# A change to a kernel

A Trainium2 kernel in raw Bass. Each change is traced through the code before it is run; then its result is given, and at the end why.

## The inputs

From the reference program:

~~~python
kernel_name = 'mk_prb_d2_jaxref_r8_c8ced8'
~~~

The reference program's inputs, by name, type and shape:

~~~text
L0_attn_x: float32 [2, 512, 256]
L0_attn_Wq: float32 [256, 128]
L0_attn_Wk: float32 [256, 128]
L0_attn_Wkg1: float32 [256, 16]
L0_attn_Wkg2: float32 [16, 128]
L0_attn_bkg2: float32 [128]
L0_attn_Wv: float32 [256, 256]
L0_attn_Wg: float32 [256, 256]
L0_attn_bg: float32 [256]
L0_attn_Wo: float32 [256, 256]
L0_attn_ln1_w: float32 [256]
L0_attn_ln2_w: float32 [256]
L0_attn_W1: float32 [256, 704]
L0_attn_W3: float32 [256, 704]
L0_attn_W2: float32 [704, 256]
L0_ffn_w_gate_up: float32 [2048, 256]
L0_ffn_w_proj: float32 [256, 1024]
L1_attn_w_qkv: float32 [256, 768]
L1_attn_b_qkv: float32 [768]
L1_attn_w_out: float32 [256, 256]
L1_attn_b_out: float32 [256]
L1_ffn_Wq: float32 [256, 256]
L1_ffn_Wk: float32 [256, 256]
L1_ffn_Wv: float32 [256, 256]
L1_ffn_Wo: float32 [256, 256]
L1_ffn_w_ln1: float32 [256]
L1_ffn_w_ln2: float32 [256]
L1_ffn_Wr: float32 [8, 256]
L1_ffn_Wg: float32 [8, 512, 256]
L1_ffn_Wu: float32 [8, 512, 256]
L1_ffn_Wd: float32 [8, 256, 512]
~~~

## The kernel

This version passes the check below. Parts that the changes do not touch are left out, as marked.

~~~python
import math
import numpy as np
import concourse.bass as bass
from concourse import mybir
from concourse.alu_op_type import AluOpType as ALU
F32 = mybir.dt.float32
F32R = mybir.dt.float32r
BF16 = mybir.dt.bfloat16
I32 = mybir.dt.int32
U32 = mybir.dt.uint32
ACT = mybir.ActivationFunctionType
AX = mybir.AxisListType
P = 128
D = 256
KC = D // P
CH = 512
NC = 2
TPC = CH // P
NT = NC * TPC
H = 16
HD = D // H
KD = 8
FF_STEPS = 8
# ... lines 24 to 28 left out
EPS = 1e-5
EPS_F32 = float(np.finfo(np.float32).eps)
RSQRT_SEED = float(0x5F3759DF)
NEG = -1.0e30
# ... lines 33 to 39 stand in the diff
    out, at = [], 0
    for name, n in SEGMENTS:
# ... lines 42 to 46 left out
JOBS = jobs()
# ... lines 48 to 51 left out
NYS = 4
EARLY = 3
# ... lines 54 to 60 stand in the diff
    def tick(self, key):
        self.n += 1
        known = self.order.setdefault(key, self.n)
        assert known == self.n, (key, known, self.n)
        return self.sem, 1
    def upto(self, key):
        return self.sem, self.order.get(key, 1)
def build(nc, orders, w_pack, t_pack, c_pack, r_pack, e_pack, vec_pack, bias_pack, x_in, out):
    from contextlib import ExitStack
    ctx = ExitStack()
    with ctx:
        tallies = {}
        def tally(name):
            tallies[name] = Tally(ctx.enter_context(nc.semaphore(name)), orders.setdefault(name, {}))
            return tallies[name]
# ... lines 76 to 89 left out
        ident = sb("ident", [P], F32)
        rope = sb("rope", [TPC, 8], F32)
        iota8 = sb("iota8", [8], F32)
        one = sb("one", [2], F32)
        maskf = sb("maskf", [P], F32)
        identb = sb("identb", [P], BF16)
        maskb = sb("maskb", [P], BF16)
        vec = sb("vec", [16], F32)
        bias = sb("bias", [1280], F32)
        X = sb("X", [NT, D], F32)
        rows = sb("rows", [NT, ROW], F32)
        XN = rows[:, :, 0:D]
        xa_at = cursor[0]
        XA = sb("XA", [NT, D], F32)
        xt_at = cursor[0]
        XTh = sb("XTh", [KC, NC * CH], F32R)
        XTl = sb("XTl", [KC, NC * CH], F32R)
        x1_at = cursor[0]
        X1h = sb("X1h", [KC, NC * CH], F32R)
        X1l = sb("X1l", [KC, NC * CH], F32R)
        NSTG = 3
# ... lines 111 to 113 left out
        hm = sb("hm", [3, CH], F32)
# ... lines 115 to 117 left out
        mv = sb("mv", [TPC, 2], F32)
        small = sb("small", [12, 64], F32)
# ... lines 120 to 124 left out
        def plan(items, start):
            o, made = start, {}
            for name, shape, dt in items:
                made[name] = at(name, shape, dt, o)
                o += size(shape, dt)
                assert o <= limit, (name, o, limit)
            return made, o
# ... lines 132 to 135 left out
        m1, _ = plan([("w1h", [2, SWH], F32R), ("w1l", [2, SWH], F32R), ("w3h", [2, SWH], F32R),
                      ("w3l", [2, SWH], F32R)], ffw_at)
        qka_at = o
        m2, o = plan([("QT", [NC * CH], F32), ("KT", [NC * CH], F32), ("AT", [NC * CH], F32)], o)
        m3, _ = plan([("w2h", [6, D], F32R), ("w2l", [6, D], F32R)], qka_at)
# ... lines 141 to 144 left out
        o_w_at = proj_w_at + 15 * 1024
        m4, o = plan(names0 + [("sel", [4, P], F32R), ("selt", [15 * H], F32), ("KGh", [CH], F32R), ("KGl", [CH], F32R),
# ... lines 147 to 154 stand in the diff
        for s in range(2):
            q, o = plan([(f"Qs{s}", [H, CH], BF16), (f"Ks{s}", [H, CH], BF16)], slot_at[s])
            stacks.append((q[f"Qs{s}"], q[f"Ks{s}"]))
        qkv_w, _ = plan([("qkv0h", [2 * 768], F32R), ("qkv0l", [2 * 768], F32R), ("qkv1h", [2 * 768], F32R),
# ... lines 159 to 167 left out
        l1a, _ = plan([("P3", [2, 3, 4, CH], BF16)], o)
        l1c, o2 = plan([("qkt", [3, CH], F32), ("rr", [2, CH], F32), ("rt", [2, 4, 4, 8], F32), ("P3c", [4, CH], BF16)], mlp_at)
        p3x, _ = plan([("P3x", [2, 4, CH], BF16)], xa_at)
        wo_w, _ = plan([("wo0h", [512], F32R), ("wo0l", [512], F32R), ("wo1h", [512], F32R), ("wo1l", [512], F32R),
                        ("wrh", [256], F32R), ("wrl", [256], F32R)], x1_at)
# ... lines 173 to 176 left out
        def flat(t):
            a = t[:]
            return a if len(a.shape) == 2 else a.rearrange("p a b -> p (a b)")
        moe, _ = plan([("wall", [NE * EW], F32)], region + 4608)
        m, _ = plan([("xga", [XGA, ROW], F32)], region + 103424)
# ... lines 182 to 190 left out
        m, _ = plan([("yt", [2, NT, D], F32)], region + 4608)
        moe.update(m)
        m, _ = plan([("ys", [NYS, D], F32)], xa_at)
        moe.update(m)
        m, _ = plan([("A3h", [KC, CH], F32R), ("A3l", [KC, CH], F32R)], region + 4608)
# ... lines 196 to 214 left out
        Wh, Wl = {}, {}
# ... lines 216 to 225 left out
        banks = [ctx.enter_context(nc.psum_tensor(f"bank{i}", [P, CH], F32)) for i in range(8)]
        pieces = nc.dram_tensor("pieces", [4, 4, 3, P, CH], BF16).ap()
        results = nc.dram_tensor("results", [(2 * NT + BLOCKS) * P, D], F32).ap()
        sorted_rows = nc.dram_tensor("sorted_rows", [BLOCKS * P, ROW], F32).ap()
# ... lines 230 to 246 left out
        act_chain = tally("act_chain")
        pool_chain = tally("pool_chain")
# ... lines 249 to 254 stand in the diff
        dproj = tally("projection_taken")
        decay = tally("decay_ready")
# ... lines 257 to 264 stand in the diff
        qs = tally("gla_readout")
        red = tally("gla_reduced")
# ... lines 267 to 294 left out
        setup = tally("constants_cast")
# ... lines 296 to 316 left out
        FF = [s for c in range(NC) for s in steps_of(("ff", c))]
        SWS = [s for c in range(NC) for s in steps_of(("sw", c))]
        LAG = 2
# ... lines 320 to 322 left out
        def tile(u):
            a, c = branch(PN[u // TPC])
# ... lines 325 to 382 stand in the diff
            if later_w is not None:
                for k_ in (2 * (i - later_w), 2 * (i - later_w) + 1):
                    if 0 <= k_ < 6:
                        ORDER.append(("w", ("w1", "w3")[k_ // 3], k_ % 3))
# ... lines 387 to 427 left out
        after = {}
# ... lines 429 to 466 left out
        last = [x for k in sorted(after) if k >= N_HEADS for x in after[k]]
# ... lines 468 to 501 left out
        def stack(sp, n, half, j):
            h0, h1 = 8 * half, 8 * half + 8
            Q, K = stacks[n % 2]
            for dst, blk, (row, part, parts) in ((K, 2, STACK_K[j]), (Q, 0, STACK_Q[2 * j]), (Q, 0, STACK_Q[2 * j + 1])):
                src = pieces[n, blk + half, part:part + parts].rearrange("c (r h) t -> (c r) h t", h=8)
                sp.dma_start(dst[row:row + HD * parts, h0:h1, :], src).then_inc(s_stack[n % 2][half], 16)
        @block.sync
# ... lines 509 to 515 stand in the diff
                o += n
            sp.dma_start(vec[:], vec_pack).then_inc(s_const, 16)
            sp.dma_start(bias[:], bias_pack).then_inc(s_const, 16)
            sp.dma_start(X[:, TPC:NT, :], x_in[1].rearrange("(t p) d -> p t d", p=P)).then_inc(s_x[1], 16)
            def load(j):
                if j >= NSTG:
                    sp.wait_ge(*w_split.upto(j - NSTG))
                _n, _c, m, src = JOBS[j]
                sp.dma_start(stg[:, j % NSTG, 0:m], w_pack[:, src:src + m]).then_inc(s_stg[j % NSTG], 16)
# ... lines 525 to 531 stand in the diff
                sp.dma_start(L0["wf"][:, i % 2, :], t_pack[:, p * CH:(p + 1) * CH]).then_inc(s_wf[i % 2], 16)
            for j in range(n0, LAST_JOB["qkv0"] + 1):
# ... lines 534 to 614 left out
        def _(pe):
# ... lines 616 to 619 left out
            def claim(b, who, key):
                if b in held:
                    pe.wait_ge(*held[b][0].upto(held[b][1]))
                held[b] = (who, key)
            def transposes(b, rows, n=TPC):
                for t in range(n):
                    last = nc.tensor.transpose(banks[b][:, t * P:(t + 1) * P], rows(t), ident[:])
                return last
            def product(outap, terms, start=True, stop=True, **kw):
                n = len(terms)
                for i, (a, b_) in enumerate(terms):
                    last = nc.tensor.matmul(outap, a, b_, start=start and i == 0, stop=stop and i == n - 1, **kw)
                return last
            def feature(b, w, n, col, M, xh, xl, c):
                h_, l_ = wv(Wh[w], n), wv(Wl[w], n)
                cs = slice(c * CH, (c + 1) * CH)
# ... lines 636 to 640 left out
            def token(outap, w, n, col, N, xh, xl, t, **kw):
                h_, l_ = wv(Wh[w], n), wv(Wl[w], n)
                ts = slice(t * P, (t + 1) * P)
                terms = []
                for k in range(KC):
                    terms += [(xh[:, k, ts], h_[:, k, col:col + N]), (xh[:, k, ts], l_[:, k, col:col + N]),
                              (xl[:, k, ts], h_[:, k, col:col + N])]
                return product(outap, terms, **kw)
# ... lines 649 to 707 stand in the diff
                for b, gate, who in ((gb, True, sgr), (ub, False, hmr)):
                    claim(b, who, s)
                    key = ("gate" if gate else "up", s)
                    cs = slice(c * CH, (c + 1) * CH)
                    if kind == "ff":
                        if c == 0:
                            pe.wait_ge(*t_put.upto(m // 2 + (0 if gate else 4)))
                        col = (0 if gate else 1024) + m * P
# ... lines 716 to 719 left out
            def mlp_out(s, yb):
# ... lines 721 to 727 left out
                M = SW[m] if kind == "sw" else P
# ... lines 729 to 747 left out
                    last = nc.tensor.matmul(banks[4][:, t:t + 1], L0["acc"][:, c, t * P:(t + 1) * P], one[:, 0:1],
                                            start=t == 0, stop=True, skip_group_check=True)
# ... lines 750 to 768 left out
                nc.tensor.matmul(banks[d % 2][:], L0["sel"][:, v % 4, :], L0["VT"][:, d // 8 * 2 + v // 4, cs], start=True, stop=True)\
# ... lines 770 to 778 left out
                    last = nc.tensor.matmul(banks[2][32 * j:32 * j + 32, :], L0["selt"][:, o:o + 32], readout(i),
                                            start=g % 2 == 0, stop=g % 2 == 1, skip_group_check=True)
# ... lines 781 to 894 left out
            def block_out(i):
# ... lines 896 to 899 left out
                w0 = place_of[i] + 2 * KC * EI
                product(banks[b][:, 0:D], [(moe["hT"][:, i % 2, m * P:(m + 1) * P], wall[:, bass.ds(w0 + m * D, D)])
                                           for m in range(EI // P)])\
                    .then_inc(*mm.tick(("dn", i)))
# ... lines 904 to 910 stand in the diff
                    if it[1] == 0:
                        pe.wait_ge(*setup.upto("sel"))
# ... lines 913 to 1009 left out
                    nc.tensor.matmul(banks[7][:, 0:NE * NT], ones_m, L1["before"][:], start=False, stop=True,
                                     skip_group_check=True)
# ... lines 1012 to 1025 left out
        def _(act):
            def link(ins):
                ins.then_inc(*act_chain.tick(act_chain.n))
                act.wait_ge(*act_chain.upto(act_chain.n - 1))
            def high(dst, b, key, scale=None, M=P):
                act.wait_ge(*mm.upto(key))
                src = banks[b][0:M, :]
                if scale is None:
                    ins = nc.scalar.copy(dst, src)
                else:
                    ins = nc.scalar.activation(dst, src, ACT.Copy, scale=scale)
                ins.then_inc(*hi.tick(key))
            act.wait_ge(s_const, CONSTS)
            def project(c, j):
                cs = slice(c * CH, (c + 1) * CH)
# ... lines 1041 to 1068 stand in the diff
                act.wait_ge(*mm.upto(("gate", s)))
                if s >= 2:
                    act.wait_ge(*hmr.upto(s - 2))
                nc.scalar.activation(sg[0:M, s % 2, :], banks[gb][0:M, :], ACT.Silu).then_inc(*sgr.tick(s))
            def mlp_high(s):
                (kind, c), m, n = steps[s]
                M = SW[m] if kind == "sw" else P
# ... lines 1076 to 1114 left out
                    act.wait_ge(*mm.upto(("st", g, i_)))
                    nc.scalar.activation(pt[:, g % 4, lo_:lo_ + w], banks[b][:, 0:w], ACT.Exp).then_inc(*ex.tick((g, i_)))
# ... lines 1117 to 1128 stand in the diff
                    act.wait_ge(*dproj.upto(("z", it[1])))
                    link(nc.scalar.activation(hm[:, 1, :], hm[:, 0, :], ACT.Abs))
                    nc.scalar.activation(hm[:, 1, :], hm[:, 1, :], ACT.Exp, scale=-1.0).then_inc(*decay.tick(("e", it[1])))
                elif op == "e1":
                    act.wait_ge(*dproj.upto(("e1", it[1])))
                    nc.scalar.activation(hm[:, 1, :], hm[:, 1, :], ACT.Ln).then_inc(*decay.tick(("ln", it[1])))
                elif op == "sp":
                    c = it[1]
                    act.wait_ge(*dproj.upto(("sp", c)))
                    nc.scalar.activation(L0["AT"][:, c * CH:(c + 1) * CH], hm[:, 1, :], ACT.Exp, scale=-1.0 / 16)\
                        .then_inc(*decay.tick(("a", c)))
                elif op == "silug":
                    _, c, pr = it
                    act.wait_ge(*dproj.upto(("g", c, pr)))
                    v = XA[:, c * TPC + 2 * pr:c * TPC + 2 * pr + 2, :]
# ... lines 1144 to 1151 stand in the diff
                    mlp_high(it[1])
                elif op == "ot":
# ... lines 1154 to 1157 left out
                    nc.scalar.copy(L0["OT"][:, half, :], banks[2][:]).then_inc(*ot_copied.tick((c, half)))
# ... lines 1159 to 1161 left out
                elif op in ("got", "xat"):
                    _, c, k = it
                    high(X1h[:, k, c * CH:(c + 1) * CH], spare(c, k), (op, 0, c, k),
                         scale=None if op == "got" else vec[:, 2 + k:3 + k])
# ... lines 1166 to 1245 left out
        def _(dve):
            def tell(ins):
                ins.then_inc(*dve_chain.tick(dve_chain.n))
            def told():
                dve.wait_ge(*dve_chain.upto(dve_chain.n - 1))
            def link(ins):
                tell(ins)
                told()
            def rsqrt_guess(y_, v, n, tmp):
# ... lines 1255 to 1266 stand in the diff
            def stats(src, c):
                for t in range(TPC):
                    tell(nc.vector.bn_stats(st6[:, t, :], src[:, c * TPC + t, :]))
                told()
# ... lines 1271 to 1282 stand in the diff
                for v, dst, r in (rows if layer == 1 else rows[::-1]):
                    for t in range(TPC):
                        g = c * TPC + t
                        ins = nc.vector.tensor_scalar(dst[:, g, :], X[:, g, :], mv[:, t, 0:1], r[:, t:t + 1], ALU.subtract, ALU.mult)
                        if t < TPC - 1:
                            tell(ins)
                    ins.then_inc(*xn_ready.tick((layer, c, v)))
                for v in ("xt", "x1"):
                    dve.wait_ge(*xn_ready.upto((layer, c, v)))
            def low(dst, b, hi_t, key, scale=None):
                dve.wait_ge(*hi.upto(key))
                if scale is None:
                    ins = nc.vector.tensor_tensor(dst, banks[b][:], hi_t.bitcast(F32), ALU.subtract)
                else:
                    ins = nc.vector.scalar_tensor_tensor(dst, banks[b][:], scale, hi_t.bitcast(F32), ALU.mult, ALU.subtract)
                ins.then_inc(*lo.tick(key))
# ... lines 1299 to 1344 stand in the diff
                    if p < 8:
                        dst, n = L0["wgu"][:, :, 2 * p * P:(2 * p + 2) * P], 2 * P
# ... lines 1347 to 1353 stand in the diff
                M = SW[m] if kind == "sw" else P
                dve.wait_ge(*mm.upto(("up", s)))
# ... lines 1356 to 1368 left out
                nc.vector.tensor_scalar(v, banks[4][:, 0:TPC], 1.0 / 1024, EPS_F32, ALU.mult, ALU.add).then_inc(*dproj.tick(("ss", c)))
# ... lines 1370 to 1381 left out
                nc.vector.tensor_tensor(banks[i % 2][:], L0["KT"][:, c * CH:(c + 1) * CH], banks[i % 2][:], ALU.mult)\
# ... lines 1383 to 1573 left out
                nc.vector.tensor_tensor(before, upto_, both, ALU.subtract).then_inc(*mixed.tick("before"))
# ... lines 1575 to 1593 left out
                    tell(nc.vector.tensor_reduce(L1["slot"][:, j, :], L1["place"][:, j].rearrange("p e t -> p t e"), AX.X, ALU.add))
                told()
                nc.vector.tensor_copy(L1["slot_i"][:], L1["slot"][:]).then_inc(*placed.tick("rank"))
            def place_owners():
# ... lines 1598 to 1617 left out
                nc.vector.tensor_copy(small[:, 9, 0:1], w_rows[:, 0:1]).then_inc(*placed.tick("owner"))
            for it in ORDER:
# ... lines 1620 to 1643 stand in the diff
                    nc.vector.tensor_scalar(hm[:, 1, :], hm[:, 1, :], 1.0, None, ALU.add).then_inc(*dproj.tick(("e1", it[1])))
                elif op == "sp":
                    dve.wait_ge(*dproj.upto(("neg", it[1])))
                    dve.wait_ge(*decay.upto(("ln", it[1])))
                    nc.vector.tensor_tensor(hm[:, 1, :], hm[:, 1, :], hm[:, 2, :], ALU.add).then_inc(*dproj.tick(("sp", it[1])))
                elif op == "scan":
# ... lines 1650 to 1656 stand in the diff
                elif op == "ss":
                    ff_out(it[1])
# ... lines 1659 to 1664 left out
                elif op in ("got", "xat"):
                    _, c, k = it
                    cs = slice(c * CH, (c + 1) * CH)
                    low(X1l[:, k, cs], spare(c, k), X1h[:, k, cs], (op, 0, c, k),
                        scale=None if op == "got" else vec[:, 2 + k:3 + k])
# ... lines 1670 to 1774 left out
        def _(pool):
            def split_job(j):
# ... lines 1777 to 1779 left out
                src = stg[:, j % NSTG, 0:m]
                nc.gpsimd.tensor_scalar(h_, src, 1.0, 0.0, ALU.mult, ALU.add).then_inc(*pool_chain.tick(pool_chain.n))
                pool.wait_ge(*pool_chain.upto(pool_chain.n - 1))
                nc.gpsimd.tensor_tensor(l_, src, h_.bitcast(F32), ALU.subtract).then_inc(*w_split.tick(j))
            def seg(name):
# ... lines 1785 to 1792 stand in the diff
                if kind == "sw":
                    pool.wait_ge(*ahr.upto(s))
                    nc.gpsimd.tensor_tensor(al[0:M, s % 3, :], hm[0:M, s % 3, :], ah[0:M, s % 3, :].bitcast(F32),
                                            ALU.subtract).then_inc(*alr.tick(s))
                else:
                    pool.wait_ge(*sqr.upto(s))
                    if m == 0:
                        ins = nc.gpsimd.tensor_scalar(L0["acc"][:, c, :], L0["sq"][:, 0, :], 1.0, 0.0, ALU.mult, ALU.add)
                    else:
                        pool.wait_ge(*accr.upto(s - 1))
                        ins = nc.gpsimd.tensor_tensor(L0["acc"][:, c, :], L0["acc"][:, c, :], L0["sq"][:, 0, :], ALU.add)
# ... lines 1804 to 1811 left out
                nc.gpsimd.tensor_tensor(readout(i), L0["QT"][:, c * CH:(c + 1) * CH], L0["S"][:, i % 2, :],
                                        ALU.mult).then_inc(*qs.tick(i))
            def rotate(u):
# ... lines 1815 to 1818 left out
                for dst, src, w in ((rt[:, 0], qv[:, :, 0:4], wide(0, 4)), (rt[:, 1, :, 0:2], qv[:, :, 2:4], wide(4, 2)),
                                    (rt[:, 1, :, 2:4], qv[:, :, 0:2], wide(6, 2))):
                    nc.gpsimd.tensor_tensor(dst, src, w, ALU.mult).then_inc(*pool_chain.tick(pool_chain.n))
                pool.wait_ge(*pool_chain.upto(pool_chain.n - 1))
                nc.gpsimd.tensor_tensor(qv[:, :, 0:4], rt[:, 0], rt[:, 1], ALU.add).then_inc(*rotated.tick(("qkt", u)))
                pool.wait_ge(*rotated.upto(("qkt", u)))
# ... lines 1825 to 1831 stand in the diff
                elif op == "w":
                    if it[1] == "w2":
                        pool.wait_ge(*red.upto(N_GLA // 4 - 1))
                    elif it[1] in ("w1", "w3"):
                        pool.wait_ge(*y.upto(FF[-1]))
                    elif it[1] in ("wo0", "wo1", "wr"):
                        pool.wait_ge(*mm.upto(("v", N_TILES // 2 - 1)))
                    else:
                        pool.wait_ge(*mm.upto(("st", 3 * H - 1, 2)))
# ... lines 1841 to 1902 left out
def pack_inputs(inp):
    f = {k: np.asarray(v) for k, v in inp.items()}
    def rows(w, n=None):
        K, N = w.shape
# ... lines 1907 to 1930 left out
    pr = f["L0_ffn_w_proj"].reshape(2, P, 2, 4, P).transpose(4, 0, 2, 3, 1).reshape(P, -1)
    t_pack = np.concatenate([gu, pr], 1)
    vec = np.zeros((P, 16), np.float32)
# ... lines 1934 to 1941 left out
def constants(ln2):
    ident = np.eye(P, dtype=np.float32)
    r = np.arange(P)
    sel = (r[:, None, None] % 64 == (np.arange(4)[None, :, None] * H + (r // KD)[None, None, :])).astype(np.float32)
    selt = np.zeros((P, 15 * H), np.float32)
    selt[r, 7 * H + r // KD] = 1
    pos = (np.arange(TPC)[None, :] * P + r[:, None]).astype(np.float32)
    inv = (1.0 / np.float32(10000.0) ** (np.arange(0, 4, 2, dtype=np.float32) / 4)).astype(np.float32)
    ang = (pos[:, :, None] * inv).astype(np.float32)
    co, si = np.cos(ang), np.sin(ang)
    rope = np.concatenate([co, co, -si, si], 2).astype(np.float32)
# ... lines 1953 to 1959 stand in the diff
             "blocks": np.broadcast_to(np.arange(BLOCKS), (P, BLOCKS)), "ln2": np.broadcast_to(ln2, (P, D))}
    r_pack = np.concatenate([route[n] for n, _ in ROUTE], 1).astype(np.float32)
    return c_pack, r_pack
def kernel(**inputs):
    import concourse.bacc as _bacc
    from concourse.bass_utils import run_bass_kernel_spmd as _run
    w_pack, t_pack, e_pack, vec, bias = pack_inputs(inputs)
# ... lines 1967 to 1982 left out
~~~

## The check

Each version is built for the chip and then run in the instruction-level simulator with its race detector on. The run must end, and the outputs must be finite and agree with the reference within bounds. A version can fail by a data race, a semaphore race, a deadlock, NaN or inf, wrong values, a read of memory that it has not written, or a refusal by the build. The simulator fills memory that was never written with NaN and refuses most reads of bytes that still belong to an earlier tile.

## Change 1, to the kernel above

~~~diff
--- before.py
+++ after.py
@@ -33,7 +33,7 @@
 STACK_Q = [(0, 0, 1), (16, 0, 1), (32, 0, 1), (48, 1, 1), (64, 1, 1), (80, 2, 1)]
 STACK_K = [(0, 0, 3), (48, 0, 2), (80, 0, 1)]
 STG = 512
-SEGMENTS = [("kg1", 2 * P), ("q", 2 * P), ("k", 2 * P), ("v", 2 * D), ("g", 2 * D), ("kg2", P), ("o", 2 * D),
+SEGMENTS = [("kg1", 2 * P), ("q", 2 * P), ("k", 2 * P), ("kg2", P), ("v", 2 * D), ("g", 2 * D), ("o", 2 * D),
             ("w1", 2 * SWH), ("w3", 2 * SWH), ("w2", 6 * D), ("qkv1", 2 * 768), ("qkv0", 2 * 768),
             ("wo1", 2 * D), ("wr", 2 * P), ("wo0", 2 * D)]
 def jobs():
@@ -54,7 +54,7 @@
 XGA = 11
 XG_PARTS = [(0, NC * CH // P), (NC * CH // P, NC * CH // P + XGA), (NC * CH // P + XGA, BLOCKS)]
 ROUTE = [("tri", P), ("ones", P), ("carry", NE * NT), ("blocks", BLOCKS), ("ln2", D)]
-CONST = [("ident", P), ("sel", 4 * P), ("selt", 15 * H), ("rope", TPC * 8), ("iota", 8), ("one", 2), ("mask", P), ("grp", 3 * P)]
+CONST = [("ident", P), ("sel", 4 * P), ("selt", 15 * H), ("rope", TPC * 8), ("iota", 8), ("one", 2), ("mask", P), ("grp", 2 * P)]
 class Tally:
     def __init__(self, sem, order):
         self.sem, self.order, self.n = sem, order, 0
@@ -147,8 +147,8 @@
                       ("sq", [1, CH], F32), ("acc", [2, CH], F32)], o)
         m5, o1 = plan([("OT", [2, CH], F32), ("otok", [TPC, D], F32), ("cen", [TPC, D], F32)], proj_w_at)
         assert o1 <= o_w_at
-        m6, o2 = plan([("wf", [2, CH], F32), ("ab", [2, CH], BF16), ("sgn", [2, CH], BF16), ("scl", [2, CH], BF16),
-                       ("tern", [2, CH], BF16), ("over", [2, CH], BF16), ("grp", [3, P], BF16)], o)
+        m6, o2 = plan([("wf", [2, CH], F32), ("ab", [4, CH], BF16), ("sgn", [4, CH], BF16), ("scl", [2, CH], BF16),
+                       ("tern", [2, CH], BF16), ("over", [2, CH], BF16), ("grp", [2, P], BF16)], o)
         L0 = {**r0, **m0, **m1, **m2, **m3, **m4, **m5, **m6}
         slot_at = [region + 50176, region]
         stacks = []
@@ -249,6 +249,7 @@
         mm = tally("products_done")
         w_split = tally("weights_split")
         xn_ready = tally("normed_ready")
+        factors = tally("norm_factors")
         hi = tally("high_parts")
         lo = tally("low_parts")
         proj = tally("projection_copied")
@@ -257,8 +258,8 @@
         sgl = tally("silu_g_ready")
         t_abs = tally("ternary_abs")
         t_scl = tally("ternary_scale")
-        t_sgn = tally("ternary_signs_kept")
-        t_over = tally("ternary_excess")
+        t_sgn = tally("ternary_digits")
+        t_over = tally("ternary_difference")
         t_put = tally("ternary_stored")
         ug = tally("gla_update")
         sc = tally("gla_state")
@@ -325,58 +326,64 @@
             return a, c, c * TPC + u % TPC
         PIECES = [0, 4, 8, 10, 1, 5, 2, 6, 9, 11, 3, 7]
         N_GLA = NC * H
-        V_BANK, G_BANK = 4, 6
-        def x_bank(v, k):
-            return k if v == "xt" else (2, 4)[k]
+        def x_bank(c, v, k):
+            if c == 0:
+                return (2 if v == "x1" else 6) + k
+            return 4 + k if v == "x1" else 3
+        def p_bank(c, j):
+            return ((0, 1, 2, 4, 5, 6, 7, 3), (4, 5, 5, 4, 5, 4, 5, 4))[c][j]
         VALUE = [0, 2, 4, 6, 1, 3, 5, 7]
         def readout(i):
             return L0["QS"][:, i % 8, :] if i % 8 < 2 else QSX[:, i % 8 - 2, :]
-        ff_slot = {2 + int(1.5 * s): s for s in FF}
+        ff_slot = {6 + int(1.5 * s): s for s in FF}
         later = {10: [("ot", 0, 0)], 18: [("ot", 0, 1)], 34: [("ot", 1, 1)]}
         GN = [("otok", 0, 0), ("otok", 0, 1), ("gn", 0, 0), ("gn", 0, 1), ("gn", 0, 2), ("got", 0, 0), ("got", 0, 1),
               ("wo", 0, 0), ("wo", 0, 1), ("rms", 0, 0), ("xat", 0, 0), ("xat", 0, 1)]
         for x, at_ in zip(GN, [19, 20, 21, 24, 24, 25, 26, 27, 28, 30, 32, 33]):
             later.setdefault(at_, []).append(x)
         later.setdefault(26, []).append(("ot", 1, 0))
-        def stages(slot, *which):
-            return [("tern", PIECES[slot], w) for w in which] if slot < len(PIECES) else []
+        def tern(slot, stage):
+            return [("tern", PIECES[slot], stage)] if 0 <= slot < len(PIECES) else []
         def begin(slot):
-            return [("ternA", PIECES[slot])] if slot < len(PIECES) else []
-        T_AHEAD = 3
+            return [("ternA", PIECES[slot])] if 0 <= slot < len(PIECES) else []
+        AHEAD = 0
         pj = lambda c, *js: [("proj", c, j) for j in js]
-        ORDER = [("norm", 0, 0), ("norm", 0, 1), ("tr", 0), ("norm", 1, 0), ("norm", 1, 1), ("cast",)] + pj(0, 0, 1, 2, 3, 4, 5, 6, 7)
-        ORDER += [("tr", 1)] + begin(0) + [("z", 0)] + pj(1, 0) + stages(0, 0) + pj(1, 1, 2) + [("e1", 0)] + stages(0, 1) + begin(1)
-        ORDER += pj(1, 3) + stages(0, 2) + pj(1, 4) + stages(0, 3) + [("sp", 0)] + stages(1, 0) + pj(1, 5) + begin(2) + stages(1, 1)
-        ORDER += pj(1, 6) + stages(1, 2) + pj(1, 7) + [("z", 1)] + stages(1, 3) + stages(2, 0) + [("e1", 1)] + stages(2, 1, 2, 3)
-        later[0] = [("sp", 1)]
+        low_at = lambda c, *js: [("low", c, j) for j in js]
+        tr = lambda c, v, *ks: [("tr", c, v, k) for k in ks]
+        ORDER = [("norm", 0, 0), ("norm", 0, 1)] + tr(0, "x1", 0, 1) + [("norm", 1, "stat")] + pj(0, 0) + [("cast",)] + pj(0, 1, 2, 7)
+        ORDER += [("z", 0), ("norm", 1, "guess")] + pj(0, 3) + [("e1", 0), ("norm", 1, "newton")] + low_at(0, 3) + pj(0, 4)
+        ORDER += [("sp", 0)] + low_at(0, 4) + [("norm", 1, 1)] + pj(0, 5, 6) + begin(0)
+        second = {0: tr(1, "x1", 0, 1) + low_at(0, 5), 1: pj(1, 0, 1) + low_at(0, 6), 2: pj(1, 7) + [("z", 1)] + pj(1, 2),
+                  3: pj(1, 3) + [("e1", 1)] + tr(0, "xt", 0), 4: low_at(1, 3) + [("sp", 1)] + pj(1, 4) + tr(0, "xt", 1),
+                  5: low_at(1, 4) + pj(1, 5, 6) + low_at(1, 5, 6), 15: tr(1, "xt", 0), 16: tr(1, "xt", 1)}
         for c in range(NC):
             for pr in range(2):
-                later[2 + 2 * c + pr] = [("silug", c, pr)]
+                later.setdefault(6 + 2 * c + pr, []).append(("silug", c, pr))
         last_in = later_w = None
         for i in range(N_GLA + 4):
-            p = i + T_AHEAD
-            ORDER += begin(p) + stages(p, 0)
+            p = i + AHEAD
+            ORDER += tern(p - 2, 2)
             for op, stage in (("rep", 0), ("upd", 1)):
                 if 0 <= i - stage < N_GLA:
                     ORDER.append((op, i - stage))
-            ORDER += stages(p, 1)
+            ORDER += tern(p - 1, 1)
             for op, stage in (("scan", 1), ("read", 2)):
                 if 0 <= i - stage < N_GLA:
                     ORDER.append((op, i - stage))
-            ORDER += stages(p, 2)
             if last_in is not None:
                 ORDER.append(("hm", last_in))
                 last_in = None
+            ORDER += second.get(i, [])
             if 0 <= i - 3 < N_GLA and (i - 3) % 4 == 3:
                 ORDER.append(("red", (i - 3) // 4))
-            ORDER += stages(p, 3)
             if i in ff_slot:
                 last_in = ff_slot[i]
                 ORDER.append(("in", last_in))
-                if last_in >= LAG:
-                    ORDER.append(("out", last_in - LAG))
-                    if (last_in - LAG) % FF_STEPS == FF_STEPS - 1:
-                        ORDER.append(("ss", (last_in - LAG) // FF_STEPS))
+            ORDER += tern(p, 0) + begin(p + 1)
+            if i in ff_slot and last_in >= LAG:
+                ORDER.append(("out", last_in - LAG))
+                if (last_in - LAG) % FF_STEPS == FF_STEPS - 1:
+                    ORDER.append(("ss", (last_in - LAG) // FF_STEPS))
             if i - 1 in ff_slot and ff_slot[i - 1] == FF[-1]:
                 ORDER += [("out", s) for s in FF[-LAG:]] + [("ss", NC - 1)]
                 later_w = i + 1
@@ -509,7 +516,7 @@
         def _(sp):
             sp.dma_start(X[:, 0:TPC, :], x_in[0].rearrange("(t p) d -> p t d", p=P)).then_inc(s_x[0], 16)
             o = 0
-            for (name, n), t in zip(CONST, (ident, L0["wf"], L0["selt"], rope, iota8, one, maskf, L0["acc"])):
+            for (name, n), t in zip(CONST, (ident, L0["acc"], L0["selt"], rope, iota8, one, maskf, L0["sq"])):
                 src = c_pack[:, o:o + n]
                 dst = flat(t)[:, 0:n]
                 sp.dma_start(dst, src).then_inc(s_const, 16)
@@ -525,7 +532,6 @@
             n0 = LAST_JOB["o"] + 1
             for j in range(n0):
                 load(j)
-            sp.wait_ge(*setup.upto("sel"))
             for i, p in enumerate(PIECES):
                 if i >= 2:
                     sp.wait_ge(*t_abs.upto((PIECES[i - 2], 1)))
@@ -649,59 +655,53 @@
             def wait_w(name):
                 pe.wait_ge(*w_split.upto(LAST_JOB[name]))
             pe.wait_ge(s_const, CONSTS)
-            def rows_to_features(c):
-                for v, src in (("x1", XA), ("xt", XN)):
-                    pe.wait_ge(*xn_ready.upto((0, c, v)))
-                    for k in range(KC):
-                        b = x_bank(v, k)
-                        key = (v, 0, c, k)
-                        claim(b, lo, key)
-                        transposes(b, lambda t: src[:, c * TPC + t, k * P:(k + 1) * P]).then_inc(*mm.tick(key))
+            def rows_to_features(c, v, k):
+                src = XA if v == "x1" else XN
+                pe.wait_ge(*xn_ready.upto((0, c, v)))
+                b, key = x_bank(c, v, k), (v, 0, c, k)
+                claim(b, lo, key)
+                transposes(b, lambda t: src[:, c * TPC + t, k * P:(k + 1) * P]).then_inc(*mm.tick(key))
             def project(c, j):
                 if j == 0:
                     for k in range(KC):
                         pe.wait_ge(*lo.upto(("x1", 0, c, k)))
+                b = p_bank(c, j)
                 if j < 5:
-                    b, w, n, col, who, key = [(0, "kg1", P, 0, lo, ("kg", 0, c)), (1, "q", P, 0, proj, ("q", c)),
-                                              (2, "k", P, 0, dproj, ("k", c)), (V_BANK, "v", D, 0, lo, ("v", 0, c, 0, 1)),
-                                              (V_BANK + 1, "v", D, P, lo, ("v", 0, c, 1, 1))][j]
+                    w, n, col, who, key = [("kg1", P, 0, lo, ("kg", 0, c)), ("q", P, 0, proj, ("q", c)), ("k", P, 0, dproj, ("k", c)),
+                                           ("v", D, 0, lo, ("v", 0, c, 0, 1)), ("v", D, P, lo, ("v", 0, c, 1, 1))][j]
                     wait_w(w)
                     claim(b, who, key)
                     feature(b, w, n, col, P, X1h, X1l, c).then_inc(*mm.tick(key[0:4]))
                 elif j < 7:
                     pr = j - 5
                     wait_w("g")
-                    claim(G_BANK + pr, dproj, ("g", c, pr))
+                    claim(b, dproj, ("g", c, pr))
                     for i in range(2):
-                        last = token(banks[G_BANK + pr][:, i * D:(i + 1) * D], "g", D, 0, D, X1h, X1l, c * TPC + 2 * pr + i)
+                        last = token(banks[b][:, i * D:(i + 1) * D], "g", D, 0, D, X1h, X1l, c * TPC + 2 * pr + i)
                     last.then_inc(*mm.tick(("g", c, pr)))
                 else:
                     wait_w("kg2")
                     pe.wait_ge(*lo.upto(("kg", 0, c)))
-                    claim(0, dproj, ("z", c))
-                    product(banks[0][:], [(Wh["kg2"][:], L0["KGh"][:]), (Wh["kg2"][:], L0["KGl"][:]),
+                    claim(b, dproj, ("z", c))
+                    product(banks[b][:], [(Wh["kg2"][:], L0["KGh"][:]), (Wh["kg2"][:], L0["KGl"][:]),
                                           (Wl["kg2"][:], L0["KGh"][:])]).then_inc(*mm.tick(("z", c)))
             def ternary(p, stage):
-                i = PIECES.index(p) % 2
-                ab, scl, over = L0["ab"][:, i, :], L0["scl"][:, i, :], L0["over"][:, i, :]
-                same_group, minus_half, minus = (L0["grp"][:, j, :] for j in range(3))
-                kw = dict(skip_group_check=True)
+                i = PIECES.index(p)
+                ab, scl, over = L0["ab"][:, i % 4, :], L0["scl"][:, i % 2, :], L0["over"][:, i % 2, :]
+                same_group, minus_half = L0["grp"][:, 0, :], L0["grp"][:, 1, :]
+                claim(3, (t_scl, t_sgn, t_put)[stage], p)
                 if stage == 0:
                     pe.wait_ge(*t_abs.upto((p, 0)))
                     pe.wait_ge(*setup.upto("grp"))
-                    claim(3, t_put, p)
-                    last = nc.tensor.matmul(banks[3][:], same_group, ab, start=True, stop=True, **kw)
+                    last = nc.tensor.matmul(banks[3][:], same_group, ab, start=True, stop=True)
                 elif stage == 1:
                     pe.wait_ge(*t_scl.upto(p))
-                    nc.tensor.matmul(banks[3][:], identb[:], ab, start=True, stop=False, **kw)
-                    last = nc.tensor.matmul(banks[3][:], minus_half, scl, start=False, stop=True, **kw)
-                elif stage == 2:
-                    pe.wait_ge(*t_sgn.upto(p))
-                    last = nc.tensor.matmul(banks[3][:], minus_half, scl, start=False, stop=True, **kw)
+                    nc.tensor.matmul(banks[3][:], identb[:], ab, start=True, stop=False)
+                    last = nc.tensor.matmul(banks[3][:], minus_half, scl, start=False, stop=True)
                 else:
                     pe.wait_ge(*t_over.upto(p))
-                    nc.tensor.matmul(banks[3][:], identb[:], ab, start=True, stop=False, **kw)
-                    last = nc.tensor.matmul(banks[3][:], minus, over, start=False, stop=True, **kw)
+                    nc.tensor.matmul(banks[3][:], identb[:], ab, start=True, stop=False)
+                    last = nc.tensor.matmul(banks[3][:], identb[:], over, start=False, stop=True)
                 last.then_inc(*mm.tick(("tern", p, stage)))
             def mlp_in(s, gb, ub):
                 (kind, c), m, n = steps[s]
@@ -904,7 +904,7 @@
             for it in ORDER:
                 op = it[0]
                 if op == "tr":
-                    rows_to_features(it[1])
+                    rows_to_features(*it[1:])
                 elif op == "proj":
                     project(it[1], it[2])
                 elif op == "rep":
@@ -1041,28 +1041,26 @@
                 if j == 0:
                     if c == 1:
                         act.wait_ge(*mm.upto(("z", 0)))
-                    high(L0["KGh"][:], 0, ("kg", 0, c))
+                    high(L0["KGh"][:], p_bank(c, 0), ("kg", 0, c))
                 elif j == 1:
                     act.wait_ge(*mm.upto(("q", c)))
-                    nc.scalar.copy(L0["QT"][:, cs], banks[1][:]).then_inc(*proj.tick(("q", c)))
+                    nc.scalar.copy(L0["QT"][:, cs], banks[p_bank(c, 1)][:]).then_inc(*proj.tick(("q", c)))
                 elif j in (3, 4):
                     value_high(c, j - 3)
             def value_high(c, h2):
                 cs = slice(c * CH, (c + 1) * CH)
                 act.wait_ge(*mm.upto(("v", 0, c, h2)))
                 for s in range(2):
-                    nc.scalar.copy(L0["VT"][0:64, 2 * h2 + s, cs], banks[V_BANK + h2][64 * s:64 * s + 64, :])\
+                    nc.scalar.copy(L0["VT"][0:64, 2 * h2 + s, cs], banks[p_bank(c, 3 + h2)][64 * s:64 * s + 64, :])\
                         .then_inc(*hi.tick(("v", 0, c, h2, s)))
             def absolute(p):
                 i = PIECES.index(p)
                 act.wait_ge(s_wf[i % 2], 16 * (i // 2 + 1))
-                if i >= 2:
-                    act.wait_ge(*t_put.upto(PIECES[i - 2]))
-                nc.scalar.activation(L0["ab"][:, i % 2, :], L0["wf"][:, i % 2, :], ACT.Abs).then_inc(*t_abs.tick((p, 0)))
-                nc.scalar.activation(L0["sgn"][:, i % 2, :], L0["wf"][:, i % 2, :], ACT.Sign).then_inc(*t_abs.tick((p, 1)))
-            def excess(p):
-                act.wait_ge(*mm.upto(("tern", p, 2)))
-                nc.scalar.copy(L0["over"][:, PIECES.index(p) % 2, :], banks[3][:]).then_inc(*t_over.tick(p))
+                if i >= 4:
+                    act.wait_ge(*mm.upto(("tern", PIECES[i - 4], 2)))
+                    act.wait_ge(*t_sgn.upto(PIECES[i - 4]))
+                nc.scalar.activation(L0["ab"][:, i % 4, :], L0["wf"][:, i % 2, :], ACT.Abs).then_inc(*t_abs.tick((p, 0)))
+                nc.scalar.activation(L0["sgn"][:, i % 4, :], L0["wf"][:, i % 2, :], ACT.Sign).then_inc(*t_abs.tick((p, 1)))
             def mlp_gate(s, gb):
                 (kind, c), m, n = steps[s]
                 M = SW[m] if kind == "sw" else P
@@ -1117,12 +1115,12 @@
             for it in ORDER:
                 op = it[0]
                 if op == "tr":
-                    c = it[1]
+                    _, c, v, k = it
                     cs = slice(c * CH, (c + 1) * CH)
-                    for k in range(KC):
-                        high(X1h[:, k, cs], x_bank("x1", k), ("x1", 0, c, k), scale=vec[:, k:k + 1])
-                    for k in range(KC):
-                        high(XTh[:, k, cs], x_bank("xt", k), ("xt", 0, c, k))
+                    if v == "x1":
+                        high(X1h[:, k, cs], x_bank(c, v, k), ("x1", 0, c, k), scale=vec[:, k:k + 1])
+                    else:
+                        high(XTh[:, k, cs], x_bank(c, v, k), ("xt", 0, c, k))
                 elif op == "proj":
                     project(it[1], it[2])
                 elif op == "z":
@@ -1144,8 +1142,6 @@
                     nc.scalar.activation(v, v, ACT.Silu).then_inc(*sgl.tick((c, pr)))
                 elif op == "ternA":
                     absolute(it[1])
-                elif op == "tern" and it[2] == 2:
-                    excess(it[1])
                 elif op == "in":
                     mlp_gate(it[1], mlp_banks(it[1])[0])
                 elif op == "hm":
@@ -1255,12 +1251,13 @@
                 t_ = small[:, tmp, 0:n]
                 link(nc.vector.tensor_single_scalar(t_.bitcast(I32), v.bitcast(I32), 1, ALU.logical_shift_right))
                 link(nc.vector.tensor_scalar(y_.bitcast(I32), t_.bitcast(I32), -1.0, RSQRT_SEED, ALU.mult, ALU.add))
-            def newton(y_, v, n, tmp, times):
+            def newton(y_, v, n, tmp, times, told_by=None):
                 t_ = small[:, tmp, 0:n]
-                for _ in range(times):
+                for i in range(times):
                     link(nc.vector.scalar_tensor_tensor(t_, y_, -0.5, v, ALU.mult, ALU.mult))
                     link(nc.vector.tensor_tensor(t_, t_, y_, ALU.mult))
-                    link(nc.vector.scalar_tensor_tensor(y_, t_, 1.5, y_, ALU.add, ALU.mult))
+                    last = told_by if told_by and i == times - 1 else link
+                    last(nc.vector.scalar_tensor_tensor(y_, t_, 1.5, y_, ALU.add, ALU.mult))
             def rsqrt(y_, v, n, tmp):
                 rsqrt_guess(y_, v, n, tmp)
                 newton(y_, v, n, tmp, 3)
@@ -1271,12 +1268,20 @@
                 for t in range(TPC):
                     tell(nc.vector.bn_aggr(mv[:, t, :], st6[:, t, :]))
                 told()
-            def norm_stats(layer, c):
-                stats(X, c)
+            def norm_stats(layer, c, part=None):
+                if part in (None, "stat"):
+                    stats(X, c)
                 v, r = small[:, 0, 0:2 * TPC], small[:, 1, 0:2 * TPC]
-                tell(nc.vector.tensor_scalar(v[:, 0:TPC], mv[:, :, 1], EPS, None, ALU.add))
-                link(nc.vector.tensor_scalar(v[:, TPC:2 * TPC], mv[:, :, 1], 1.0 + EPS, EPS * EPS, ALU.mult, ALU.add))
-                rsqrt(r, v, 2 * TPC, 4)
+                if part in (None, "guess"):
+                    tell(nc.vector.tensor_scalar(v[:, 0:TPC], mv[:, :, 1], EPS, None, ALU.add))
+                    link(nc.vector.tensor_scalar(v[:, TPC:2 * TPC], mv[:, :, 1], 1.0 + EPS, EPS * EPS, ALU.mult, ALU.add))
+                    rsqrt_guess(r, v, 2 * TPC, 4)
+                    newton(r, v, 2 * TPC, 4, 1)
+                if part is None:
+                    newton(r, v, 2 * TPC, 4, 2)
+                elif part == "newton":
+                    newton(r, v, 2 * TPC, 4, 2, lambda ins: ins.then_inc(*factors.tick(c)))
+                    dve.wait_ge(*factors.upto(c))
             def norm_rows(layer, c):
                 r1, r2 = small[:, 1, 0:TPC], small[:, 1, TPC:2 * TPC]
                 rows = [("xt", XN, r1), ("x1", XA, r2)]
@@ -1299,46 +1304,49 @@
             def project(c, j):
                 cs = slice(c * CH, (c + 1) * CH)
                 if j == 0:
-                    low(L0["KGl"][:], 0, L0["KGh"][:], ("kg", 0, c))
+                    low(L0["KGl"][:], p_bank(c, 0), L0["KGh"][:], ("kg", 0, c))
                 elif j == 2:
                     dve.wait_ge(*mm.upto(("k", c)))
-                    nc.vector.tensor_scalar(L0["KT"][:, cs], banks[2][:], HD ** -0.5, None, ALU.mult).then_inc(*dproj.tick(("k", c)))
+                    nc.vector.tensor_scalar(L0["KT"][:, cs], banks[p_bank(c, 2)][:], HD ** -0.5, None, ALU.mult).then_inc(*dproj.tick(("k", c)))
                 elif j in (3, 4):
                     value_low(c, j - 3)
                 elif j in (5, 6):
                     gate_rows(c, j - 5)
-                elif j == 7:
+                else:
                     decay_rows(c)
             def value_low(c, h2):
                 cs = slice(c * CH, (c + 1) * CH)
                 for s in range(2):
                     dve.wait_ge(*hi.upto(("v", 0, c, h2, s)))
-                    nc.vector.tensor_tensor(L0["VT"][64:128, 2 * h2 + s, cs], banks[V_BANK + h2][64 * s:64 * s + 64, :],
+                    nc.vector.tensor_tensor(L0["VT"][64:128, 2 * h2 + s, cs], banks[p_bank(c, 3 + h2)][64 * s:64 * s + 64, :],
                                             L0["VT"][0:64, 2 * h2 + s, cs].bitcast(F32), ALU.subtract)\
                         .then_inc(*lo.tick(("v", 0, c, h2, s)))
             def gate_rows(c, pr):
                 dve.wait_ge(*mm.upto(("g", c, pr)))
                 t0 = c * TPC + 2 * pr
-                nc.vector.tensor_tensor(XA[:, t0:t0 + 2, :], banks[G_BANK + pr][:].rearrange("p (t d) -> p t d", t=2),
+                nc.vector.tensor_tensor(XA[:, t0:t0 + 2, :], banks[p_bank(c, 5 + pr)][:].rearrange("p (t d) -> p t d", t=2),
                                         bias[:, 0:D].unsqueeze(1).broadcast_to([P, 2, D]), ALU.add)\
                     .then_inc(*dproj.tick(("g", c, pr)))
             def decay_rows(c):
                 dve.wait_ge(*mm.upto(("z", c)))
                 if c == 1:
                     dve.wait_ge(*decay.upto(("a", 0)))
-                nc.vector.tensor_scalar(hm[:, 0, :], banks[0][:], vec[:, 8:9], None, ALU.add).then_inc(*dproj.tick(("z", c)))
+                nc.vector.tensor_scalar(hm[:, 0, :], banks[p_bank(c, 7)][:], vec[:, 8:9], None, ALU.add).then_inc(*dproj.tick(("z", c)))
                 dve.wait_ge(*dproj.upto(("z", c)))
                 nc.vector.tensor_scalar(hm[:, 2, :], hm[:, 0, :], -1.0, 0.0, ALU.mult, ALU.max)\
                     .then_inc(*dproj.tick(("neg", c)))
             def ternary(p, stage):
                 i = PIECES.index(p)
-                scl, tern = L0["scl"][:, i % 2, :], L0["tern"][:, i % 2, :]
+                scl, digit = L0["scl"][:, i % 2, :], L0["tern"][:, i % 2, :]
                 dve.wait_ge(*mm.upto(("tern", p, stage)))
                 if stage == 0:
+                    if i >= 2:
+                        dve.wait_ge(*t_over.upto(PIECES[i - 2]))
+                        dve.wait_ge(*mm.upto(("tern", PIECES[i - 2], 1)))
                     nc.vector.tensor_scalar(scl, banks[3][:], 1.0 / 64, 1e-8, ALU.mult, ALU.max).then_inc(*t_scl.tick(p))
                 elif stage == 1:
                     dve.wait_ge(*t_abs.upto((p, 1)))
-                    nc.vector.scalar_tensor_tensor(tern, banks[3][:], 0.0, L0["sgn"][:, i % 2, :], ALU.is_gt, ALU.mult)\
+                    nc.vector.scalar_tensor_tensor(digit, banks[3][:], 0.0, L0["sgn"][:, i % 4, :], ALU.is_gt, ALU.mult)\
                         .then_inc(*t_sgn.tick(p))
                 else:
                     dve.wait_ge(*t_sgn.upto(p))
@@ -1347,7 +1355,7 @@
                     else:
                         rt, q4 = (p - 8) // 2, (p - 8) % 2 * 4
                         dst, n = L0["wpr"][:, q4:q4 + 4, rt * P:(rt + 1) * P], P
-                    nc.vector.tensor_tensor(dst, banks[3][:].rearrange("p (k n) -> p k n", n=n), tern.rearrange("p (k n) -> p k n", n=n),
+                    nc.vector.tensor_tensor(dst, banks[3][:].rearrange("p (k n) -> p k n", n=n), digit.rearrange("p (k n) -> p k n", n=n),
                                             ALU.mult).then_inc(*t_put.tick(p))
             def mlp(s, ub):
                 (kind, c), m, n = steps[s]
@@ -1620,24 +1628,27 @@
                 op = it[0]
                 if op == "norm":
                     _, c, stage = it
-                    if stage == 0:
+                    if stage in (0, "stat"):
                         dve.wait_ge(s_x[c], 16)
-                    (norm_stats if stage == 0 else norm_rows)(0, c)
+                    if stage == 1 and c == 0:
+                        norm_rows(0, c)
+                    elif stage != 1:
+                        norm_stats(0, c, stage or None)
                 elif op == "cast":
                     nc.vector.tensor_copy(identb[:], ident[:]).then_inc(*setup.tick("identb"))
                     nc.vector.tensor_copy(maskb[:], maskf[:]).then_inc(*setup.tick("maskb"))
-                    nc.vector.tensor_copy(flat(L0["grp"]), flat(L0["acc"])[:, 0:3 * P]).then_inc(*setup.tick("grp"))
-                    nc.vector.tensor_copy(flat(L0["sel"]), flat(L0["wf"])[:, 0:4 * P]).then_inc(*setup.tick("sel"))
+                    nc.vector.tensor_copy(flat(L0["grp"]), flat(L0["sq"])[:, 0:2 * P]).then_inc(*setup.tick("grp"))
+                    nc.vector.tensor_copy(flat(L0["sel"]), flat(L0["acc"])[:, 0:4 * P]).then_inc(*setup.tick("sel"))
                 elif op == "tr":
-                    c = it[1]
+                    _, c, v, k = it
                     cs = slice(c * CH, (c + 1) * CH)
-                    if c == 0:
+                    if (c, v, k) == (0, "x1", 0):
                         dve.wait_ge(s_const, CONSTS)
-                    for k in range(KC):
-                        low(X1l[:, k, cs], x_bank("x1", k), X1h[:, k, cs], ("x1", 0, c, k), scale=vec[:, k:k + 1])
-                    for k in range(KC):
-                        low(XTl[:, k, cs], x_bank("xt", k), XTh[:, k, cs], ("xt", 0, c, k))
-                elif op == "proj":
+                    if v == "x1":
+                        low(X1l[:, k, cs], x_bank(c, v, k), X1h[:, k, cs], ("x1", 0, c, k), scale=vec[:, k:k + 1])
+                    else:
+                        low(XTl[:, k, cs], x_bank(c, v, k), XTh[:, k, cs], ("xt", 0, c, k))
+                elif op == "proj" and it[2] in (0, 2, 7) or op == "low":
                     project(it[1], it[2])
                 elif op == "e1":
                     dve.wait_ge(*decay.upto(("e", it[1])))
@@ -1650,7 +1661,7 @@
                     gla_scan(it[1])
                 elif op == "upd":
                     gla_update(it[1])
-                elif op == "tern" and it[2] != 2:
+                elif op == "tern":
                     ternary(it[1], it[2])
                 elif op == "hm":
                     mlp(it[1], mlp_banks(it[1])[1])
@@ -1785,8 +1796,23 @@
                 for j in range(len(JOBS)):
                     if JOBS[j][0] == name:
                         split_job(j)
-            for n in ("kg1", "q", "k", "v", "g", "kg2", "o"):
+            for n in ("kg1", "q", "k", "kg2", "v", "g", "o"):
                 seg(n)
+            def norm_rows(c):
+                r1, r2 = small[:, 1, 0:TPC], small[:, 1, TPC:2 * TPC]
+                pool.wait_ge(*factors.upto(c))
+                for v, dst, r in (("x1", XA, r2), ("xt", XN, r1)):
+                    for t in range(TPC):
+                        g = c * TPC + t
+                        ins = nc.gpsimd.tensor_scalar(dst[:, g, :], X[:, g, :], mv[:, t, 0:1], r[:, t:t + 1], ALU.subtract, ALU.mult)
+                    ins.then_inc(*xn_ready.tick((0, c, v)))
+            def difference(p):
+                i = PIECES.index(p)
+                pool.wait_ge(*t_scl.upto(p))
+                if i >= 2:
+                    pool.wait_ge(*mm.upto(("tern", PIECES[i - 2], 2)))
+                nc.gpsimd.tensor_tensor(L0["over"][:, i % 2, :], L0["scl"][:, i % 2, :], L0["ab"][:, i % 4, :], ALU.subtract)\
+                    .then_inc(*t_over.tick(p))
             def mlp(s):
                 (kind, c), m, n = steps[s]
                 M = SW[m] if kind == "sw" else P
@@ -1825,7 +1851,11 @@
             qkv_jobs = [j for j in range(len(JOBS)) if JOBS[j][0] in ("qkv0", "qkv1")]
             for it in ORDER:
                 op = it[0]
-                if op == "read":
+                if op == "norm" and it[1:] == (1, 1):
+                    norm_rows(1)
+                elif op == "tern" and it[2] == 1:
+                    difference(it[1])
+                elif op == "read":
                     read_out(it[1])
                 elif op == "hm":
                     mlp(it[1])
@@ -1953,7 +1983,7 @@
     iota = np.broadcast_to(np.arange(8, dtype=np.float32), (P, 8))
     parts = {"ident": ident, "sel": sel.reshape(P, -1), "selt": selt, "rope": rope.reshape(P, -1), "iota": iota,
              "one": np.ones((P, 2), np.float32), "mask": np.where(r[None, :] > r[:, None], NEG, 0.0),
-             "grp": np.concatenate([r[:, None] // 64 == r[None, :] // 64, -0.5 * ident, -ident], 1)}
+             "grp": np.concatenate([r[:, None] // 64 == r[None, :] // 64, -0.5 * ident], 1)}
     c_pack = np.concatenate([parts[n] for n, _ in CONST], 1).astype(np.float32)
     route = {"tri": r[:, None] < r[None, :], "ones": np.ones((P, P)),
              "carry": np.broadcast_to(np.arange(NE * NT) % NT > 0, (P, NE * NT)),
~~~

### Trace

1. Hunks in order.
- SEGMENTS: "kg2" moves before "v". CONST "grp" shrinks from 3*P to 2*P.
- m6: ab and sgn go from 2 to 4 slots, grp from 3 to 2.
- New semaphore `factors`; the t_* tallies are renamed.
- New `x_bank(c, v, k)` and `p_bank(c, j)`. ORDER is rebuilt with single `tr` items, `low` items, split norms and a `second` table. ff_slot starts at 6.
- SP: "sel" is staged in acc and "grp" in sq; the wait on setup "sel" is dropped.
- PE: rows_to_features takes one (c, v, k), project uses p_bank, and ternary has three stages, each claiming bank 3.
- ACT: banks via p_bank and x_bank, 4-slot ab/sgn, and `excess` removed.
- DVE: norm_stats is split into stat/guess/newton, newton takes `told_by`, the cast sources move, the "low" op appears, and ternary gains waits.
- Pool: segment order changes; new `norm_rows(1)` and `difference(p)`.
- constants: grp loses `-ident`.

2. Packing. CONST lists grp as 2*P = 256 columns, and parts["grp"] holds two 128-column matrices. The SP loop zips eight names with eight destinations. sel's 512 columns fit acc's 1024 and grp's 256 fit sq's 512. The cast reads `flat(L0["sq"])[:, 0:2 * P]` and `flat(L0["acc"])[:, 0:4 * P]`, so each has a writer under the right name.

3. The dropped SP wait on "sel". It protected wf while wf staged sel. No constant lands in wf now, so the first t_pack load has nothing to overwrite. Closed. acc is rewritten by Pool at m == 0 of ff, in slot 6 or later. PE's first `rep` waits `setup.upto("sel")`, but the path from there to Pool's acc write passes through lines left out.

4. m6 space. ab grows 2*512*2 = 2048 bytes, sgn 2048, grp shrinks 256: net 3840 bytes per partition. The total and the limit depend on lines left out, so no sum can be formed.

5. Ternary on bank 3. Does stage 1 overwrite the sums before DVE reads them? PE: `claim(3, (t_scl, t_sgn, t_put)[stage], p)`. Stage 1 waits on t_scl for p, the reader of stage 0; later claims wait on their predecessors' readers. Each group starts with start=True and ends with stop=True. over = scl - ab, so stage 2 gives ab + (scl - ab) = scl up to bf16 rounding of the difference, in place of the former excess path.

6. Ternary slots. ab and sgn are reused at i >= 4; ACT waits for `mm` of stage 2 and for `t_sgn` of PIECES[i-4]. Pool's read of ab is covered too, since stage 2's PE waits `t_over.upto(p)`. over is reused after mm stage 2 of i-2. scl is reused after t_over and mm stage 1 of i-2. Closed. Pool's operands are all SBUF, and its "tern" handling takes stage 1 only.

7. Split norm for c = 1. DVE runs "stat", "guess", "newton"; the last Newton step increments `factors` with key 1 and DVE waits for it. Pool waits `pool.wait_ge(*factors.upto(c))` and reads mv and small, both written before. X chunk 1 arrived under `s_x[1]`, which DVE waited on before the statistics. Data is ordered. Operands are SBUF, with scalars mv and r per partition, legal in form.

8. The counting of xn_ready. Which value does PE wait for? `Tally.tick` does `self.n += 1` and `self.order.setdefault(key, self.n)`, with `assert known == self.n`. The number is thus the position in the order in which the builder traces the ticks, not the order in time. The bodies stand in the file as sync, pe, act, dve, pool; the pool body is traced after the whole dve body.

9. The ticks by hand. DVE's norm_rows(0, 0), rows reversed: (0,0,"x1") = 1, (0,0,"xt") = 2. Before the change DVE also ticked (0,1,"x1") = 3 and (0,1,"xt") = 4, all before layer 1. Now `if stage == 1 and c == 0: norm_rows(0, c)` leaves c = 1 to Pool. DVE's norm_rows still carries `rows if layer == 1 else rows[::-1]` and ticks `(layer, c, v)`, so it serves layer 1. The call sites for layer 1 are left out. With its two chunks and two kinds, DVE's layer 1 takes 3, 4, 5, 6.
Pool's ticks `xn_ready.tick((0, c, v))` are then traced: (0,1,"x1") = 7 and (0,1,"xt") = 8.

10. Could the two-pass table cure this? `upto` returns `self.order.get(key, 1)`, so the final pass uses the recorded numbers, and the assert demands that they repeat the trace order. No printed line renumbers by time.

11. Run it. After DVE's chunk 0 rows the semaphore is 2. DVE's own waits in norm_rows want 1 and 2 and pass. Newton increments factors; Pool adds two, reaching 4. At ORDER slot i = 0, `second[0]` starts with tr(1, "x1", 0): PE does `pe.wait_ge(*xn_ready.upto((0, c, v)))` with c = 1, that is xn_ready >= 7. The missing increments come from DVE's layer 1 norm, which comes later in ORDER. In that same slot ACT and DVE wait for mm ("x1",0,1,0) in `high` and `low`, which PE has not produced. DVE cannot reach layer 1, so PE waits for ever.

12. Would a semaphore race be met first? The DVE increments precede `factors` in DVE order, with DVE's waits on both rows, and Pool increments only after factors. Up to 4 the increments are ordered. The later mix of engines is never reached.

13. Remaining banks. p_bank(0,7) = 3 is claimed with `dproj ("z", 0)` before ternary claims bank 3; chunk 1 x1 uses 4 and 5 and xt bank 3, each claimed in `rows_to_features`. z for c = 1 on bank 4 waits for kg's lo. No earlier failure shows here.

14. Weighing. The ternary pipeline and the staging hold on the printed lines. The move of chunk 1's row scaling to Pool puts a second engine's ticks on a tally numbered by trace order, so PE's layer 0 wait gets a value that only layer 1 can supply. That stop is certain on every schedule, provided layer 1's norm ticks xn_ready from DVE, as the `layer == 1` branch indicates. The forecast is a deadlock at PE's first chunk 1 transpose.

Verdict before the run: it deadlocks (chance of passing: 7 in 100).

### Result

The version deadlocked.

~~~text
DeadlockException: Deadlock detected!
simulate(): machine quiescent with 15 timeline(s) still parked — deadlock:
  Core 0: DVE waits for ACT, ACT waits for PE, PE waits for DVE.
  Core 0: DVE is stuck at I-7795 (TensorScalarPtr, kernel.py:1302): high_parts (Sem151) is 7 and must be >= 8. ACT I-5942 (Activation, kernel.py:1036) would add 1, but ACT is stuck at it; 38 more ins
~~~

## Trying a fix

Steps 8 to 11 found it: `high_parts` at 7, with DVE needing 8 at line 1302 and ACT at 1036 holding that increment, is the ("x1", 0, 1, 0) pair behind PE's wait. Pool's trace-last `xn_ready` ticks must leave that tally; `factors` can carry them.

~~~diff
--- before.py
+++ after.py
@@ -658,5 +658,5 @@
             def rows_to_features(c, v, k):
                 src = XA if v == "x1" else XN
-                pe.wait_ge(*xn_ready.upto((0, c, v)))
+                pe.wait_ge(*(xn_ready.upto((0, c, v)) if c == 0 else factors.upto((c, v))))
                 b, key = x_bank(c, v, k), (v, 0, c, k)
                 claim(b, lo, key)
@@ -1806,5 +1806,5 @@
                         g = c * TPC + t
                         ins = nc.gpsimd.tensor_scalar(dst[:, g, :], X[:, g, :], mv[:, t, 0:1], r[:, t:t + 1], ALU.subtract, ALU.mult)
-                    ins.then_inc(*xn_ready.tick((0, c, v)))
+                    ins.then_inc(*factors.tick((c, v)))
             def difference(p):
                 i = PIECES.index(p)
~~~

On `factors` DVE's tick is 1 and Pool's are 2 for x1 and 3 for xt, in trace order and in time. Pool adds only after waiting for 1, so DVE's wait is not raced. `xn_ready` returns to DVE alone, with layer 1 likely at 3 to 6, and no semaphore is added. A left-out waiter on the old chunk 1 keys, or a later hidden race in the new schedule, remains the risk; the printed bank claims give no second deadlock. Chance of passing: 73 in 100.

The patched version passed the check.

The pass confirms that Pool's two chunk 1 increments, counted on `factors`, suffice for PE; it was in the simulator, and the patched version was not run on a chip. The patch cures the fault and adds no order. The row scaling stays on Pool. What it does not show is layer 1's "3 to 6", a guess at left-out call sites that the forecast marks as likely. No other printed place needs the same mend.

## Why change 1 failed

The rule is in `Tally.tick`: a key's number is its place in the build's trace, so a wait counts on every tick traced before it, whenever those execute. Before the change DVE alone ticked layer 0's rows, in the order in which it executed them, so trace order and execution order agreed. The waits are in the instruction streams, so a chip would hang as well (not run).

The trace in hindsight. Steps 8, 9 and 11 decided it: trace-order numbering, Pool traced after DVE, and the cycle at the first chunk 1 transpose. One detail of step 11 is false: DVE does not wait for mm in `low`; it waits there on `hi` (`dve.wait_ge(*hi.upto(key))`), and only ACT waits for mm, in `high`. The cycle stands all the same. Step 1's "the t_* tallies are renamed" holds for t_sgn and t_over only. The net 3840 bytes, the banks and the ticks recount correctly. Numbers 3 to 6 for layer 1, and so 7 and 8 for Pool, rest on left-out call sites; "PE waits for DVE" supports that DVE owes increments but does not print the value. Step 11's placing of DVE's layer 1 norm later in ORDER rests on left-out lines too. Steps 3 and 4 stayed open on left-out lines; the patched version leaves that staging and those sizes alone, so its pass settles both for the check.

To carry over. When a change moves a tick to another engine on a tally numbered in build order, recount the moved key's value against every tick traced before it, including those that execute later.
